# A change to a kernel

A Trainium2 kernel in raw Bass. Each change is traced through the code before it is run; then its result is given, and at the end why.

## The inputs

From the reference program:

~~~python
kernel_name = 'mk_hybrid_d2_jaxref_r8_174a96'
~~~

The reference program's inputs, by name, type and shape:

~~~text
L0_attn_a_x: float32 [2, 1024, 128]
L0_attn_a_Wq: float32 [1024, 128]
L0_attn_a_Wk: float32 [256, 128]
L0_attn_a_Wv: float32 [256, 128]
L0_attn_a_Wo: float32 [128, 1024]
L0_attn_a_qA: float32 [8, 128]
L0_attn_a_qB: float32 [1024, 8]
L0_attn_a_kA: float32 [8, 128]
L0_attn_a_kB: float32 [256, 8]
L0_attn_a_vA: float32 [8, 128]
L0_attn_a_vB: float32 [256, 8]
L0_attn_a_oA: float32 [8, 1024]
L0_attn_a_oB: float32 [128, 8]
L0_attn_b_Wq: float32 [128, 128]
L0_attn_b_bq: float32 [128]
L0_attn_b_Wk: float32 [128, 128]
L0_attn_b_bk: float32 [128]
L0_attn_b_Wv: float32 [128, 128]
L0_attn_b_bv: float32 [128]
L0_attn_b_Wo: float32 [128, 128]
L0_attn_b_bo: float32 [128]
L0_ffn_gate_query: float32 [16, 128]
L0_ffn_log_temp: float32 []
L0_ffn_w1: float32 [16, 128, 512]
L0_ffn_b1: float32 [16, 512]
L0_ffn_w2: float32 [16, 512, 128]
L0_ffn_b2: float32 [16, 128]
L1_attn_a_Wq: float32 [128, 128]
L1_attn_a_Wk: float32 [128, 128]
L1_attn_a_Wv: float32 [128, 128]
L1_attn_a_Wo: float32 [128, 128]
L1_attn_b_time_decay: float32 [128]
L1_attn_b_time_first: float32 [128]
L1_attn_b_time_mix_k: float32 [1, 1, 128]
L1_attn_b_time_mix_v: float32 [1, 1, 128]
L1_attn_b_time_mix_r: float32 [1, 1, 128]
L1_attn_b_W_key: float32 [128, 128]
L1_attn_b_W_value: float32 [128, 128]
L1_attn_b_W_receptance: float32 [128, 128]
L1_attn_b_W_output: float32 [128, 128]
L1_ffn_ln1_w: float32 [128]
L1_ffn_c_attn_w: float32 [128, 384]
L1_ffn_c_proj_w: float32 [128, 128]
L1_ffn_ln2_w: float32 [128]
L1_ffn_router_w: float32 [128, 8]
L1_ffn_w1: float32 [128, 2048]
L1_ffn_w2: float32 [2048, 128]
~~~

## The kernel

This version passes the check below. Parts that the changes do not touch are left out, as marked.

~~~python
from contextlib import ExitStack, contextmanager
import concourse.bass as bass
from concourse import mybir
import numpy as np
F32 = mybir.dt.float32
U32 = mybir.dt.uint32
BF16 = mybir.dt.bfloat16
F32R = mybir.dt.float32r
ALU = mybir.AluOpType
ACT = mybir.ActivationFunctionType
AX = mybir.AxisListType.X
P = 128
B, T = 2, 1024
NT = T // P
TT = B * NT
N = B * T
HALF = 512
MASKED = -1.0e30
NQ, NKV, HD, RANK = 16, 4, 64, 8
REP = NQ // NKV
LORA_SCALE = 16 / RANK
NH, HD8 = 16, 8
L0B_SCALE = 1.0 / np.sqrt(HD8 * 2.0) / 1.5
E0, DFF0, CAP, SINK = 16, 512, 32, 6
POOL_SLOTS = 3
LN_SERIES = 0.01
E1, F1, TOPK = 8, 256, 2
# ... lines 28 to 32 left out
    def sb(self, name, shape, dt=F32):
        self.names[name] = self.names.get(name, 0) + 1
        if self.names[name] > 1:
            name = f"{name}_{self.names[name]}"
        return self.ctx.enter_context(self.nc.sbuf_tensor(name, shape, dt))
# ... lines 38 to 43 left out
    S.nc.multi_engine_barrier(list(S.nc.engines), sems_to_clear=range(min(nums), max(nums) + 1))
# ... lines 45 to 56 left out
def layer_norm(S, src, loads=(), casts=()):
    with phase(S, 10) as (block, (dve_done, var_ready, std_ready, xn_ready, tp_ready, tp_read, src_landed, constants_landed, landed,
                                  cast)):
        if loads:
            @block.sync
            def _(sp):
                for n, (to, at) in enumerate(loads):
                    sp.dma_start(to, at).then_inc((src_landed, constants_landed, landed)[min(n, 2)], 16)
# ... lines 65 to 68 left out
        def _(dve):
# ... lines 70 to 86 left out
            for to, at in casts:
                dve.tensor_copy(to, at).then_inc(cast, 1)
# ... lines 89 to 109 left out
        self.chains, self.dst, self.bias, self.add_scale, self.rows = chains, dst, bias, add_scale, rows
        self.func, self.scale, self.row_bias = func, scale, row_bias
def products(S, units):
    on_dve = [u.add_scale is not None or u.row_bias is not None or (n % 2 == 0 and u.func is None) for n, u in enumerate(units)]
    before = [sum(on_dve[:n + 1]) for n in range(len(units))]
    def used(u):
        return max(sl.stop for sl, _ in u.chains)
    with phase(S, 3) as (block, (bank_ready, dve_read, act_read)):
        @block.tensor
        def _(pe):
            for n, u in enumerate(units):
                if n >= 4:
                    if on_dve[n - 4]:
                        pe.wait_ge(dve_read, before[n - 4])
                    else:
                        pe.wait_ge(act_read, n - 3 - before[n - 4])
# ... lines 126 to 130 left out
        def _(dve):
            for n, u in enumerate(units):
# ... lines 133 to 138 left out
                elif u.row_bias is not None:
                    dve.tensor_tensor(u.dst.rearrange("p (t c) -> p t c", c=P), bank.rearrange("p (t c) -> p t c", c=P),
                                      u.row_bias.unsqueeze(1).to_broadcast([P, HALF // P, P]), ALU.add).then_inc(dve_read, 1)
# ... lines 142 to 157 left out
def channel_units(S, w, dst, src=None, bias=None, func=None, scale=None):
# ... lines 159 to 161 left out
def token_units(S, w, dst, src=None, add_scale=None, bias=None):
    src = S.XTf if src is None else src
    units = []
# ... lines 165 to 169 left out
def passage(S, src, turn=None, pre=(), add=None, post=None, wcol=None, Y=None, to=None, loads=(), split=None):
    G, PS, eps = TT // 4, S.PS, 1e-5
    units = [u for g in range(G) for u in post[g]] if post else []
    per = len(units) // G
    widths = {}
    if split:
        parts, keys = split
        widths = {(g, n): min(HALF, w - g * HALF) for g in range(2) for n, w in enumerate((T, keys)) if w > g * HALF}
    on_dve = [u.row_bias is not None or n % per == per - 1 or divmod(n, per) in widths for n, u in enumerate(units)]
    before = [sum(on_dve[:n + 1]) for n in range(len(units))]
# ... lines 180 to 183 left out
    to = to or (lambda g: S.XTf[:, g * HALF:(g + 1) * HALF])
# ... lines 185 to 190 left out
    with phase(S, 19) as (block, (in_turned, in_copied, pre_ready, pre_read, stats_done, var_ready, std_ready, rstd_ready, y_done,
                                  xn_ready, tp_ready, tp_read, post_ready, dve_read, act_read, landed, part_done, rest_done,
                                  stored)):
        if loads or split:
            @block.sync
            def _(sp):
                for dst, at in loads:
                    sp.dma_start(dst, at).then_inc(landed, 16)
                for i in range(3 if split else 0):
                    for n, w in enumerate((T, keys)):
                        sp.wait_ge(part_done, max(part_no[g, n, i] for g in range(2) if (g, n) in widths))
                        for home in homes(S, 0, n, i, keys, True):
                            sp.dma_start(home.rearrange("d h t -> h d t"), parts[:, n, i, 0:w]).then_inc(stored, 16)
# ... lines 204 to 210 stand in the diff
                if g >= 2:
                    pe.wait_ge(in_copied, g - 1)
                for k in range(4):
                    m = pe.transpose(PS[:, g % 2, k * P:(k + 1) * P], turn[0][:, 4 * g + k, :], S.ident[:])
                m.then_inc(in_turned, 1)
            def first(g):
# ... lines 217 to 233 left out
            def last(g):
                pe.wait_ge(tp_read, g + 1)
                for n in range(per * g, per * (g + 1)):
                    if n >= 4:
                        if on_dve[n - 4]:
                            pe.wait_ge(dve_read, before[n - 4])
                        else:
                            pe.wait_ge(act_read, n - 3 - before[n - 4])
# ... lines 242 to 258 left out
        def _(act):
# ... lines 260 to 265 left out
            for g in range(G + 3):
# ... lines 267 to 272 left out
                if 0 <= g - 2 < G:
                    act.wait_ge(tp_ready, g - 1)
                    act.activation(to(g - 2), PS[:, g % 2, :], ACT.Copy, scale=1.0 if wcol is None else wcol).then_inc(tp_read, 1)
                if units and 0 <= g - 3 < G:
# ... lines 277 to 282 left out
                    for k, n, i in part_order if split else ():
                        if (k, i) in (((0, 0),), ((1, 0), (0, 1)), ((0, 2), (1, 1)), ((1, 2),))[g - 3]:
# ... lines 285 to 289 left out
                            else:
                                if i == 1:
                                    act.wait_ge(dve_read, before[per * k + n])
# ... lines 293 to 296 left out
        def _(dve):
# ... lines 298 to 327 left out
            for n, u in enumerate(units):
# ... lines 329 to 332 left out
                if on_dve[n]:
# ... lines 334 to 340 left out
                    elif u.row_bias is not None:
                        dve.tensor_tensor(u.dst.rearrange("p (t c) -> p t c", c=P), bank.rearrange("p (t c) -> p t c", c=P),
                                          u.row_bias.unsqueeze(1).to_broadcast([P, HALF // P, P]), ALU.add).then_inc(dve_read, 1)
                    else:
                        dve.tensor_copy(u.dst, bank).then_inc(dve_read, 1)
        @block.gpsimd
        def _(pool):
            for g in range(G if Y is not None else 0):
                pool.wait_ge(rstd_ready, g + 1)
# ... lines 350 to 363 stand in the diff
    out = []
    for side in range(2):
        js = range(4 * side, 4 * side + 4)
        for kt in range(nk(js[-1])):
            out.append((side, kt, P * next(n for n, j in enumerate(js) if nk(j) > kt)))
    return out
PBUFS, LAG = 4, 2
# ... lines 371 to 377 stand in the diff
    steps = [[] for _ in range(ng * nu + LAG + 5)]
    def spread(events, s0, n):
        for k, e in enumerate(events):
            steps[s0 + k * n // len(events)].append(e)
    if use_max:
        first, second = row_jobs(nk)
# ... lines 384 to 390 stand in the diff
                spread(jobs, s0, nu)
                steps[s0 + nu].append(whole)
            elif g >= lead:
                late = 2 if g == lead else -3
                spread(jobs, s0 + late, nu - 3 - late)
                steps[s0 + nu - 3].append(whole)
            elif second:
                rest = jobs[len(first):]
# ... lines 399 to 406 left out
    units = units_of(nk)
    for g in range(ng):
        for side in range(2):
# ... lines 410 to 413 left out
def four_heads(S, Q, K, V, AO, nk, tri, use_max, SLOTS):
    units, PS, nu, ng = units_of(nk), S.PS, len(units_of(nk)), B * NH // 4
    lead = 0 if not use_max else 2 if nu < 4 else 1
    steps = side_jobs(ng, nu, nk, use_max, lead)
    order = [e for events in steps for e in events]
    number = {e: n for n, e in enumerate(order)}
    turns = [e for e in order if e[0] == "turn"]
    turn_at = {e: k for k, e in enumerate(turns)}
# ... lines 422 to 428 stand in the diff
    part_width = (T, keys)
    chunks = [split_b(x)[:, 1, 0:w] for x, w in zip((Q, K), part_width)]
    def masked_units(U):
        return sum(meets(units[V % nu]) for V in range(U + 1))
    def meets(unit):
# ... lines 434 to 440 stand in the diff
        return HALF - units[U % nu][2] <= HALF // 2
    visits = [0]
    for U in range(total):
        visits.append(visits[-1] + (1 if narrow(U) else 2))
    with phase(S, 26) as (block, sems):
        (cols_ready, exp_done, masked, pv_done, evicted, job_ready, job_read, split_done, c_split, c_copied,
         summed, part_done, rest_done, zeroed, v_ready, ones_set, stored) = sems[:17]
        loaded, c_loaded, half_landed = sems[17:21], sems[21:25], sems[25]
        def spare(e, w):
            return PS[:, ring[number[e] % len(ring)], 0:w]
# ... lines 451 to 459 stand in the diff
                b, h0 = divmod(4 * g, NH)
                if g >= SLOTS:
# ... lines 462 to 491 stand in the diff
                        sp.wait_ge(part_done, 2 * i + n + 1)
                        for to in homes(S, 1, n, i, keys, use_max):
# ... lines 494 to 501 stand in the diff
                if e[1] < lead:
                    load_c(e)
                    if e[2] == (0,):
                        load_group(lead)
            for g in range(SLOTS if lead == 2 else 1 + sum(e[2] == (0,) for e in turns), SLOTS):
                load_group(g)
            store_batch()
            for g in range(ng):
# ... lines 510 to 514 left out
                if lead < 2 and g + SLOTS < ng:
                    load_group(g + SLOTS)
        @block.tensor
        def _(pe):
            def cols(U, h):
                (g, u), n = divmod(U, nu), visits[U] + h
                side, kt, c0 = units[u]
                if h == 0 and u == 0:
                    pe.wait_ge(loaded[g % SLOTS], per_group * (g // SLOTS + 1))
# ... lines 524 to 543 stand in the diff
                side, kt, c0 = units[u]
                b, h0 = divmod(4 * g, NH)
# ... lines 546 to 552 stand in the diff
                for i in range(4):
                    m = pe.matmul(PS[32 * i:32 * (i + 1), 7, c0:HALF], S.Vx[:, NT * b + kt, h0 + i, :],
                                  S.Pt[:, U % PBUFS, i, c0:HALF], start=kt == 0, stop=u == last_unit(units, side),
                                  skip_group_check=True)
                m.then_inc(pv_done, 1)
            def scores(e):
# ... lines 559 to 573 stand in the diff
                    if j == 3:
                        m = hide(bank[:, 3 * P:].unsqueeze(1))
                elif kind == "tail":
                    piece(i, j, 0, HALF, T, True)
                    m = hide(bank[:, 3 * P:].unsqueeze(1))
                elif kind == "three":
                    k0 = (j - 2) * P
                    piece(i, j, 0, k0, k0 + 3 * P, True)
# ... lines 582 to 611 left out
            for s, events in enumerate(steps):
                U = s - 1
# ... lines 614 to 625 left out
        def evict(eng, V):
            (g, u), side = divmod(V, nu), units[V % nu][0]
            if u == last_unit(units, side):
                out = 2 * g + side
                eng.wait_ge(pv_done, V + 1)
                if out >= 2:
                    eng.wait_ge(job_read, number["divide", (out - 2) // 2, out % 2] + 1)
# ... lines 633 to 637 left out
        def _(act):
            def parts(i):
                for n in range(2):
                    if i:
                        act.wait_ge(rest_done, 2 * (i - 1) + n + 1)
                    act.activation(S.parts[:, n, i, 0:part_width[n]], chunks[n], ACT.Copy).then_inc(part_done, 1)
            for s in range(1, total + LAG + 2):
                U = s - 1
                if use_max and U in second_batch:
                    parts(second_batch[U])
                for half in range(1 if U < total and narrow(U) else 2):
                    if U < total:
                        side, kt, c0 = units[U % nu]
                        if U >= PBUFS and half == 0:
                            act.wait_ge(pv_done, U - PBUFS + 1)
# ... lines 653 to 660 left out
                        act.activation(S.Pt[:, U % PBUFS, 2 * half:2 * half + 2, c0:HALF], PS[:, bank:bank + 2, c0:HALF], ACT.Exp).then_inc(exp_done, 1)
# ... lines 662 to 664 left out
        def _(pool):
# ... lines 666 to 668 left out
            for b in range(B):
                pool.tensor_copy(S.Vx[:, NT * b:NT * (b + 1), :, 0:HD8], V[:, b].rearrange("p t (h e) -> p t h e", e=HD8)).then_inc(v_ready, 1)
            for U in range(total):
                if use_max and U in second_batch:
                    i = second_batch[U]
                    for n in range(2 if i < 2 else 0):
                        pool.wait_ge(part_done, 2 * i + n + 1)
# ... lines 676 to 686 stand in the diff
            def split_shift(e):
                k, g, sides = turn_at[e], e[1], e[2]
                dve.wait_ge(job_read, last_rows[e] + 1)
                if 1 in sides and nk(NT - 1) > 1:
# ... lines 691 to 699 stand in the diff
                dve.tensor_copy(out[:, 2], x).then_inc(c_split, 1)
            for s, events in enumerate(steps):
                V = s - 1 - LAG
                if not use_max and 0 <= V < total:
                    evict(dve, V)
                if not use_max and s - 1 in second_batch:
# ... lines 706 to 714 left out
                for e in events:
                    n, (what, g, job) = number[e], e
                    if what == "rows":
                        kind, heads, j = job
                        i = heads[0]
                        dve.wait_ge(job_ready, n + 1)
                        best = S.nmax[:, g % 2]
                        if kind == "full":
                            scores, out = spare(e, HALF), best[:, i, j:j + 1]
                        elif kind == "tail":
                            scores, out = spare(e, HALF), best[:, i, 11:12]
                        elif kind == "three":
                            at = j if j < 4 else j + 4
                            scores, out = spare(e, 3 * P), best[:, i, at:at + 1]
# ... lines 729 to 735 stand in the diff
                        for t in turns:
                            if last_rows[t] == n:
                                split_shift(t)
                    elif what == "turn":
                        k = turn_at[e]
                        dve.wait_ge(job_ready, n + 1)
                        if k >= 2:
                            dve.wait_ge(c_loaded[turns[k - 2][1] % SLOTS], c_landed(turns[k - 2]))
                        dve.tensor_copy(S.ct[0:48 * len(job), k % 2, :], c_psum(e)).then_inc(c_copied, 1)
                        dve.wait_ge(c_copied, k + 1)
                        dve.sem_inc(job_read, 1)
                    else:
# ... lines 748 to 752 left out
                        dve.reciprocal(inv, bank[:, :, :, HD8]).then_inc(summed, 1)
                        dve.wait_ge(summed, out + 1)
                        t0 = NT * b + 4 * side
                        dve.tensor_tensor(AO[:, t0:t0 + 4, HD8 * h0:HD8 * (h0 + 4)].rearrange("p t (i d) -> p t i d", d=HD8),
                                          bank[:, :, :, 0:HD8], inv.unsqueeze(3).to_broadcast([P, 4, 4, HD8]),
                                          ALU.mult).then_inc(job_read, 1)
def narrow_attention(S, Q, K, V, nk, tri, use_max):
# ... lines 760 to 766 stand in the diff
        AO = K.rearrange("p (t c) -> p t c", c=P)
        four_heads(S, Q, K, V.rearrange("p (b t c) -> p b t c", b=B, c=P), AO, nk, tri, use_max, SLOTS)
        S.ctx = outer
    return AO, Q
# ... lines 771 to 775 left out
def wide_jobs():
    rope = [[("rope", w, u) for u in range(6)] for w in range(WINDOWS)] + [[None] * 6]
    total, at = WINDOWS * STEPS, {-1: [("lora", 0, 0)] + rope[0][:3]}
    for w in range(WINDOWS):
        (u3, u4, u5), (n0, n1, n2, n3) = rope[w][3:], rope[w + 1][:4]
        value, out = ("value", w + 1) if w + 1 < WINDOWS else None, [("out", w - 1, i) for i in range(2)]
        if w == 0:
            jobs = {1: u3, 5: ("value", 0), 6: value, 7: u4, 11: u5, 15: n0, 19: n1, 23: n2, 27: n3, 31: ("lora", 0, 1)}
        elif w % 2:
            jobs = {1: u4, 5: u5, 9: ("lora", w // B + 1, 0) if value else None, 11: n0, 15: value, 16: out[0], 17: out[1],
                    19: n1, 23: n2, 27: n3}
        else:
            jobs = {1: u4, 5: u5, 9: n0, 13: value, 15: out[0], 17: out[1], 19: n1, 23: n2, 27: n3, 31: ("lora", w // B, 1)}
# ... lines 789 to 793 left out
def wide_heads(S, D, R):
    PS, total, x = S.PS, WINDOWS * STEPS, split_b(S.XTf)
    at = wide_jobs()
    order = [job for s in sorted(at) for job in at[s]]
    number, step_of = {job: n for n, job in enumerate(order)}, {job: s for s in at for job in at[s]}
    lead = len(at[-1])
    units = [job[1:3] for job in order if job[0] == "rope"]
# ... lines 801 to 818 left out
    def targets(u):
# ... lines 820 to 823 left out
        halves, h0 = (slice(0, HD), slice(HD, P)), REP * b + k // 2 * 2 - 2
        return [(halves[i], R.Qw[halves[i], h0 + i, n], R.Qw[halves[1 - i], h0 + i, n]) for i in range(2)]
    def low_parts(u):
        return sum(len(targets(n)) for n in range(u + 1))
# ... lines 828 to 832 left out
    with phase(S, 18) as (block, (rows_ready, max_done, exp_done, inv_done, pool_normed, act_normed, turned, act_copied,
                                  dve_copied, pv_done, o_read, job_ready, job_read, summed, hi_done, lo_done,
                                  w_loaded, o_loaded)):
        def scores(s):
            return PS[:, 2 * (s % 2):2 * (s % 2) + 2, :].rearrange("p a c -> p (a c)")
        @block.sync
        def _(sp):
            for g in range(1, NKV):
# ... lines 841 to 844 left out
                sp.wait_ge(job_ready, number["out", 2 * g - 1, 1] + 1)
# ... lines 846 to 848 left out
        def _(pe):
            def spare(job):
                n, bank = number[job], bank_of(job)
                before = [m for m in range(n) if bank_of(order[m]) == bank]
                if before:
                    pe.wait_ge(job_read, before[-1] + 1)
                if job[0] == "lora":
                    _, g, part = job
                    if g:
                        pe.wait_ge(*((o_loaded, 32 * g) if part else (w_loaded, 32 * g)))
                    if part == 0:
                        for i, (c0, c1) in enumerate(((0, 256), (256, 384), (384, 448))):
                            m = pe.matmul(PS[:, bank, c0:c1], R.la[:, i, :], R.lb[:, c0:c1], start=True, stop=True)
                    else:
                        for i in range(2):
                            m = pe.matmul(PS[:, bank, i * P:(i + 1) * P], R.oa[:, i * P:(i + 1) * P], R.ob[:], start=True, stop=True)
                elif job[0] == "rope":
                    pe.wait_ge(job_read, number["lora", job[1] // B, 0] + 1)
                    m = pe.matmul(PS[:, bank, :], columns(job), x[:, job[1] % B, job[2] % 2 * HALF:(job[2] % 2 + 1) * HALF],
                                  start=True, stop=True)
                elif job[0] == "value":
                    for k in range(NT):
                        m = pe.matmul(PS[:, bank, k * HD:(k + 1) * HD], x[:, job[1] % B, k * P:(k + 1) * P], R.W[:, 384:448],
                                      start=True, stop=True)
                else:
                    _, w, part = job
                    pe.wait_ge(job_read, number["lora", w // B, 1] + 1)
                    pe.wait_ge(o_read, 4 * (w + 1))
                    for k in range(4):
                        for i in range(2):
                            m = pe.matmul(PS[:, bank, k * P:(k + 1) * P], R.OT[:, i, (4 * part + k) * P:(4 * part + k + 1) * P],
                                          R.wo[:, i, :], start=i == 0, stop=i == 1)
                m.then_inc(job_ready, 1)
            for s in range(-1, total + NT + LATE + 3):
# ... lines 883 to 910 left out
                for v in (t - 2, t - 1) if 0 < t <= total and t % 2 == 0 else ():
# ... lines 912 to 914 left out
                    if v % STEPS == 0:
                        pe.wait_ge(job_read, number["value", v // STEPS] + 1)
# ... lines 917 to 926 left out
        def _(act):
            def high(u):
                act.wait_ge(summed, u + 1)
                for rows, hi, lo in targets(u):
                    ins = act.activation(hi, R.t_cos[rows, u % 3, :], ACT.Copy)
# ... lines 932 to 957 left out
        def _(dve):
            def turn_part(job, blocks):
                u = unit_no[job[1:]]
                for i in blocks:
                    src, to = slice(32 * i, 32 * i + 32), slice(32 * (i ^ 1), 32 * (i ^ 1) + 32)
                    ins = dve.scalar_tensor_tensor(R.t_sin[to, u % 3, :], PS[src, bank_of(job), :], scale_of(job),
                                                   R.sinT[src, job[2] % 2 * HALF:(job[2] % 2 + 1) * HALF], ALU.mult, ALU.mult)
                return ins
            def read(job):
                bank = bank_of(job)
                dve.wait_ge(job_ready, number[job] + 1)
                if job[0] == "lora":
# ... lines 970 to 973 left out
                    ins = dve.scalar_tensor_tensor(dst, PS[:, bank, 0:(448, 256)[part]], LORA_SCALE, dst, ALU.mult, ALU.add)
# ... lines 975 to 982 left out
                elif job[0] == "value":
                    ins = dve.tensor_copy(R.V[:, job[1] % B, :, :].rearrange("p t c -> p (t c)"), PS[:, bank, :])
                else:
# ... lines 986 to 988 left out
                    ins = dve.scalar_tensor_tensor(dst, PS[:, bank, :], 1.0, dst, ALU.mult, ALU.add)
# ... lines 990 to 1042 left out
        self.V = S.sb("l0a_v", [P, B, NT, HD])
# ... lines 1044 to 1054 left out
def attention_l0a(S, D, loads, casts):
    with ExitStack() as ctx:
        outer, S.ctx = S.ctx, ctx
        R = Wide(S)
        layer_norm(S, S.X, casts=casts, loads=loads[:2] + [
            (R.W[:], D["l0a_w"][0]), (R.lb[:], D["l0a_lb"][0]), (R.la[:], D["l0a_la"]), (R.cosT[:], D["rope_cos"]),
            (R.sinT[:], D["rope_sin"]), (R.wo[:], D["l0a_wo"][0]), (R.oa[:], D["l0a_oa"][0]), (R.ob[:], D["l0a_ob"])] + loads[2:])
        wide_heads(S, D, R)
        S.ctx = outer
def moe_l0(S, D, post, keys=None):
    with ExitStack() as ctx:
        outer, S.ctx = S.ctx, ctx
        tA, dA = S.sb("snk_t", [P, NT, B * E0]), S.sb("snk_d", [P, NT, B * E0])
        R = B * E0
# ... lines 1069 to 1073 left out
        IB = S.sb("idx_b", [P, R * CAP])
        diag = S.sb("diag_tmp", [P, 2, P])
# ... lines 1076 to 1089 left out
        PS = S.PS
# ... lines 1091 to 1258 left out
        with phase(S, 6) as (block, (up_ready, up_read, turned, gelu_done, eo_ready, eo_read)):
            @block.tensor
            def _(pe):
# ... lines 1262 to 1278 left out
                def down(q):
# ... lines 1280 to 1282 left out
                    for b in range(B):
                        for f in range(4):
                            for i in range(4):
                                c0 = B * CAP * (i % 2) + CAP * b
                                m = pe.matmul(PS[CAP * i:CAP * (i + 1), 4 + q % 2, b * P:(b + 1) * P],
                                              H[:, (2 * q + i // 2) % 4, f, c0:c0 + CAP], W2[:, 4 * q + i, f, :], start=f == 0, stop=f == 3,
                                              skip_group_check=True)
# ... lines 1290 to 1330 left out
        units = []
# ... lines 1332 to 1338 left out
        parts = W2.rearrange("p e f c -> p (e f c)").bitcast(BF16)[:, 0:2 * 3 * T].rearrange("p (n i t) -> p n i t", n=2, i=3)
        passage(S, S.X, pre=units, post=post, split=keys and (parts, keys))
        S.ctx = outer
def attention_l0b(S, D):
    with ExitStack() as ctx:
        outer, S.ctx = S.ctx, ctx
        Q, K, V = S.qkv
# ... lines 1346 to 1349 left out
        with ExitStack() as S.ctx:
            sq = S.sb("l0b_sq", [P, 4, NT, P])
            norm, half_bo = S.sb("l0b_norm", [P, 4, NT, NH]), S.sb("l0b_half_bo", [P, P])
            parts = S.sb("l0b_parts", [P, 2, 3, T], BF16)
# ... lines 1354 to 1356 left out
            with phase(S, 13) as (block, (squared, summed, rooted, inverse, done, divided, turned, copied, halved, part_done,
# ... lines 1358 to 1383 left out
                def _(dve):
# ... lines 1385 to 1390 left out
                    for c, (x, out) in enumerate(chunks):
# ... lines 1392 to 1396 left out
                        heads = x.rearrange("p t (h e) -> p t h e", e=HD8)
# ... lines 1398 to 1400 left out
                    for i in range(2):
                        dve.wait_ge(part_done, part_no[1, i])
                        keys = chunks[1][1]
# ... lines 1404 to 1422 left out
        S.ctx = ctx
        turn = narrow_attention(S, Q, K, V, lambda j: j + 1, "diag", False)
        passage(S, S.X, turn=turn, pre=token_units(S, w["o"], S.X, src=turn[1], add_scale=0.5))
        S.ctx = outer
def channel_qkv(S, q, k, v):
    Q, K, V = S.qkv
    return by_group(channel_units(S, q, Q, scale=HD8 ** -0.5), channel_units(S, k, K),
                    token_units(S, v, V.rearrange("p (t c) -> p t c", c=P)))
# ... lines 1431 to 1435 left out
def enter_l1(S, turn, pre):
    w = S.w["c_attn"]
    with ExitStack() as ctx:
        outer, S.ctx = S.ctx, ctx
        parts = S.sb("first_parts", [P, 2, 3, T], BF16)
        passage(S, S.X, turn=turn, pre=pre, Y=S.Y, wcol=S.ln1[:], post=channel_qkv(S, *(w[:, i * P:(i + 1) * P] for i in range(3))),
                split=(parts, T))
        S.ctx = outer
def block_l1(S, D):
    with ExitStack() as ctx:
        outer, S.ctx = S.ctx, ctx
        turn = narrow_attention(S, *S.qkv, lambda j: j + 1, "diag", True)
        pairs = E1 // 2
# ... lines 1449 to 1451 left out
        passage(S, S.Y, turn=turn, pre=token_units(S, S.w["c_proj"], S.Y, src=turn[1], add_scale=1.0), wcol=S.ln2[:], loads=loads)
        moe_l1(S, W1, W2, S.Y)
        S.ctx = outer
def moe_l1(S, W1, W2, Y):
# ... lines 1456 to 1460 left out
    PS = S.PS
    psr = PS[:, 7, 0:TT * E1].rearrange("p (t e) -> p t e", e=E1)
    with phase(S, 8) as (block, (routed, shifted, exped, done, h_ready, gelu_done, y_ready, y_read)):
# ... lines 1464 to 1507 left out
        def _(dve):
# ... lines 1509 to 1513 left out
            dve.tensor_tensor(lo[:], psr, wide(mx[:].unsqueeze(2)), ALU.subtract).then_inc(shifted, 1)
# ... lines 1515 to 1542 left out
def rwkv(S, D):
    with ExitStack() as ctx:
        outer, S.ctx = S.ctx, ctx
# ... lines 1546 to 1553 left out
        passage(S, S.X, add=S.Y, to=lambda g: Xs[:, g // 2, 1 + g % 2 * HALF:1 + (g % 2 + 1) * HALF])
# ... lines 1555 to 1639 left out
                        for c in range(B):
                            act.wait_ge(r_ready, c + 1)
                            act.activation(gate[:, c], banks(0, c), ACT.Sigmoid).then_inc(gated, 1)
        enter_l1(S, None, token_units(S, S.w["rwkv"]["o"], S.X, src=out.rearrange("p b t -> p (b t)"), add_scale=1.0))
# ... lines 1644 to 1651 stand in the diff
        S = Stage(nc, ctx)
        S.X, S.XN = S.sb("x_res", [P, TT, P]), S.sb("x_norm", [P, TT, P])
        S.XTf = S.sb("x_norm_t", [P, N])
        S.stats, S.mv, S.rstd = S.sb("ln_stats", [P, TT, 6]), S.sb("ln_mv", [P, TT, 2]), S.sb("ln_rstd", [P, 2, TT])
        S.PS = ctx.enter_context(nc.psum_tensor("psum_banks", [P, 8, HALF], F32))
        packed, c0, at = S.sb("packed", [P, sum(w for _, w in PACKED)]), 0, {}
        for name, w in PACKED:
            at[name], c0 = packed[:, c0:c0 + w], c0 + w
# ... lines 1660 to 1680 stand in the diff
        attention_l0b(S, D)
        enter_l1(S, *attention_l1a(S, D))
        block_l1(S, D)
        rwkv(S, D)
        block_l1(S, D)
        with phase(S, 2) as (block, (added, stored)):
# ... lines 1687 to 1692 left out
            def _(sp):
                for g in range(4):
                    four = slice(4 * g, 4 * g + 4)
                    sp.wait_ge(added, g + 1)
                    sp.dma_start(out.rearrange(by_token, p=P)[:, four, :], S.X[:, four, :]).then_inc(stored, 16)
                sp.wait_ge(stored, 16 * 4)
def layouts(i):
    f = np.float32
    D = {"x": i["L0_attn_a_x"].reshape(N, P)}
    tr = np.transpose
# ... lines 1703 to 1707 left out
    def per_group(q, k, v):
        return np.stack([np.concatenate([tr(q[c[0]]), tr(k[c[1]]), tr(v[c[2]])], axis=1) for c in cols])
# ... lines 1710 to 1718 left out
        D[n] = tr(i[src]) if src else i["L1_ffn_c_proj_w"]
# ... lines 1720 to 1722 left out
    D["ln1"], D["ln2"] = i["L1_ffn_ln1_w"].reshape(P, 1), i["L1_ffn_ln2_w"].reshape(P, 1)
    D["tmix"] = np.stack([i[f"L1_attn_b_time_mix_{x}"].reshape(P) for x in "kvr"], axis=1)
    D["tdecay"], D["tfirst"] = i["L1_attn_b_time_decay"].reshape(P, 1), i["L1_attn_b_time_first"].reshape(P, 1)
    D["l0f_w1"] = i["L0_ffn_w1"].reshape(4, 4, P, DFF0)
    D["l0f_w2"] = i["L0_ffn_w2"].reshape(4, 4, DFF0, P)
    D["l0f_b1"] = i["L0_ffn_b1"]
    D["l0f_b2"] = i["L0_ffn_b2"].reshape(4, 4, P)
# ... lines 1730 to 1737 stand in the diff
    inv = (f(1) / np.power(f(10000.0), np.arange(0, HD, 2, dtype=f) / f(HD))).astype(f)
    ang = np.arange(T, dtype=f)[:, None] * inv[None, :]
    c, s = tr(np.cos(ang)), tr(np.sin(ang))
    D["rope_cos"], D["rope_sin"] = np.concatenate([c] * 4), np.concatenate([s, -s] * 2)
    D["packed"] = np.concatenate([D.pop(n) for n, w in PACKED], axis=1)
    return {n: np.ascontiguousarray(a) for n, a in D.items()}
# ... lines 1744 to 1748 left out
    D = {n: nc.dram_tensor(f"in_{n}", a.shape, mybir.dt.from_np(a.dtype), kind="ExternalInput").ap()
         for n, a in arrays.items()}
# ... lines 1751 to 1754 left out
~~~

## The check

Each version is built for the chip and then run in the instruction-level simulator with its race detector on. The run must end, and the outputs must be finite and agree with the reference within bounds. A version can fail by a data race, a semaphore race, a deadlock, NaN or inf, wrong values, a read of memory that it has not written, or a refusal by the build. The simulator fills memory that was never written with NaN and refuses most reads of bytes that still belong to an earlier tile.

## Change 1, to the kernel above

~~~diff
--- before.py
+++ after.py
@@ -204,7 +204,7 @@
                 if loads:
                     sp.wait_ge(landed, 16 * len(loads))
                 if split:
-                    sp.wait_ge(stored, 16 * 6)
+                    sp.wait_ge(stored, 16 * 9)
         @block.tensor
         def _(pe):
             def turn_in(g):
@@ -350,14 +350,11 @@
                 for t in range(4 * g, 4 * g + 4):
                     pool.tensor_scalar(Y[:, t, :], src[:, t, :], S.mv[:, t, 0:1], S.rstd[:, 0, t:t + 1],
                                        ALU.subtract, ALU.mult).then_inc(y_done, 1)
-def short_keys(S, b, keys):
-    return S.k_parts[b, :, :, 0:NH * keys].rearrange("d j (h t) -> d j h t", t=keys)
 def homes(S, b, n, i, keys, use_max):
     if n == 0:
         return [S.q_parts[b, i]]
-    if use_max:
-        return [short_keys(S, b, keys)[:, i]]
-    return [S.k_eight[b, c] for c in ((0, 1, 2), (3, 4, 5), (6, 7))[i]]
+    copies = ((0, 1, 2), (3, 4), (5,)) if use_max else ((0, 1, 2), (3, 4, 5), (6, 7))
+    return [S.k_eight[b, c, :, :, 0:keys] for c in copies[i]]
 def by_group(*lists):
     return list(zip(*lists))
 def units_of(nk):
@@ -371,7 +368,7 @@
 def row_jobs(nk):
     if nk(NT - 1) == 1:
         return [("window", (i,), side) for side in range(2) for i in range(4)], []
-    return ([("quads", (a, a + 1), 0) for a in (0, 2)] + [("pairs", (i,), 1) for i in range(4)]
+    return ([("quads", (a, a + 2), 0) for a in (0, 1)] + [("pairs", (i,), 1) for i in range(4)]
             + [(kind, (i,), j) for kind, j in (("three", 2), ("full", 3)) for i in range(4)],
             [(kind, (i,), j) for kind, j in (("full", 4), ("full", 5), ("three", 6), ("full", 6), ("full", 7), ("tail", 7)) for i in range(4)])
 def side_jobs(ng, nu, nk, use_max, lead):
@@ -384,7 +381,7 @@
         for g in range(ng):
             jobs = [("rows", g, job) for job in first + second]
             if g == 0:
-                jobs = sorted(jobs[:len(first)], key=lambda e: e[2][1][0] >= 2) + jobs[len(first):]
+                jobs = sorted(jobs[:len(first)], key=lambda e: e[2][1][-1] >= 2) + jobs[len(first):]
             whole = ("turn", g, (0, 1))
             s0 = 1 + (g - lead) * nu
             if g >= lead and not second:
@@ -422,7 +419,9 @@
     first, second = row_jobs(nk)
     last_rows = {e: number["rows", e[1], (second if second and e[2][-1] else first)[-1]] for e in turns}
     pairs, ring = (2, (4, 5, 6)) if use_max else (3, (6,))
-    rows_of_stack, per_group, per_batch = (75, 64, 96) if use_max else (64, 128, 176)
+    products_of, rows_of_stack, per_batch = (48, 51, 144) if use_max else (64, 64, 176)
+    parts_of_q = ((0, 3), (24, 2), (40, 1)) if use_max else ((0, 3), (24, 3), (48, 2))
+    per_group = 16 * 2 * (1 + len(parts_of_q))
     keys = P * nk(NT - 1)
     total = ng * nu
     second_batch = {(0, 1, 2)[i] if nu < 4 else (1, 4, 7)[i]: i for i in range(3)}
@@ -434,7 +433,7 @@
         side, kt, _ = unit
         return tri == "window" or 4 * side <= kt < 4 * side + 4
     def transfers_of_c(e):
-        return 1 if len(e[2]) == 2 else 4
+        return 2 if len(e[2]) == 2 else 4
     def c_landed(e):
         return 16 * sum(transfers_of_c(f) for f in turns[:turn_at[e] + 1] if f[1] % SLOTS == e[1] % SLOTS)
     def narrow(U):
@@ -451,9 +450,9 @@
         def c_psum(e):
             return spare(e, 64)[0:48 * len(e[2]), :].bitcast(BF16)
         def slot(g, i):
-            return 4 * (g % SLOTS) + i if use_max else 2 * (g % SLOTS) + i // 2
-        def stack(i):
-            return slice(0, rows_of_stack) if use_max else slice(64 * (i % 2), 64 * (i % 2) + rows_of_stack)
+            return 2 * (g % SLOTS) + i // 2
+        def stack(i, rows=rows_of_stack):
+            return slice(64 * (i % 2), 64 * (i % 2) + rows)
         @block.sync
         def _(sp):
             def load_group(g):
@@ -462,30 +461,28 @@
                     sp.wait_ge(cols_ready, visits[nu * (g - SLOTS + 1)])
                 if b:
                     sp.wait_ge(stored, per_batch)
-                at = slice(slot(g, 0), slot(g, 3) + 1)
-                for i in range(0 if use_max else 2):
-                    heads = slice(h0 + i, h0 + i + 3, 2)
-                    sp.dma_start(S.Kst[stack(i), at, :],
-                                 S.k_eight[b, :, :, heads, 0:keys].rearrange("c d h t -> (c d) h t")).then_inc(loaded[g % SLOTS], 16)
-                    for r0, parts in ((0, 3), (24, 3), (48, 2)):
-                        sp.dma_start(S.Qst[64 * i + r0:64 * i + r0 + HD8 * parts, at, :],
-                                     S.q_parts[b, 0:parts, :, heads, :].rearrange("j d h t -> (j d) h t")).then_inc(loaded[g % SLOTS], 16)
-                for i0, i1 in () if not use_max else ((0, 2), (2, 4)) if g == 0 else ((0, 4),):
+                for i0, i1 in ((0, 2), (2, 4)) if use_max and g == 0 else ((0, 4),):
                     landing = half_landed if i1 == 2 else loaded[g % SLOTS]
-                    at, heads = slice(slot(g, i0), slot(g, i1 - 1) + 1), slice(h0 + i0, h0 + i1)
-                    k_rows = short_keys(S, b, keys)[:, :, heads, :].rearrange("d j h t -> (d j) h t")
-                    q_rows = S.q_parts[b, :, :, heads, :].rearrange("j d h t -> (j d) h t")
-                    for copy in range(3):
-                        sp.dma_start(S.Kst[24 * copy:24 * (copy + 1), at, :], k_rows).then_inc(landing, 16)
-                    sp.dma_start(S.Qst[0:72, at, :], q_rows.unsqueeze(1).to_broadcast([24, 3, i1 - i0, T])).then_inc(landing, 16)
+                    at = slice(slot(g, i0), slot(g, i1 - 1) + 1)
+                    for i in range(2):
+                        heads = slice(h0 + i0 + i, h0 + i1, 2)
+                        sp.dma_start(S.Kst[stack(i, products_of), at, :],
+                                     S.k_eight[b, 0:products_of // HD8, :, heads, 0:keys].rearrange("c d h t -> (c d) h t")).then_inc(landing, 16)
+                        for r0, parts in parts_of_q:
+                            sp.dma_start(S.Qst[64 * i + r0:64 * i + r0 + HD8 * parts, at, :],
+                                         S.q_parts[b, 0:parts, :, heads, :].rearrange("j d h t -> (j d) h t")).then_inc(landing, 16)
             def load_c(e):
                 k, g, sides = turn_at[e], e[1], e[2]
                 sp.wait_ge(c_copied, k + 1)
                 at, to = slice(slot(g, 0), slot(g, 3) + 1), slice(HALF * sides[0], HALF * (sides[-1] + 1))
                 if len(sides) == 2:
-                    sp.dma_start(S.Qst[72:75, at, to], S.ct[0:96, k % 2, :]).then_inc(c_loaded[g % SLOTS], 16)
-                for i in range(4 if len(sides) == 1 else 0):
-                    sp.dma_start(S.Qst[72:75, slot(g, i), to], S.ct[12 * i:12 * (i + 1), k % 2, :]).then_inc(c_loaded[g % SLOTS], 16)
+                    for i in range(2):
+                        sp.dma_start(S.Qst[64 * i + products_of:64 * i + rows_of_stack, at, to],
+                                     S.ct[48 * i:48 * (i + 1), k % 2, :]).then_inc(c_loaded[g % SLOTS], 16)
+                for n in range(4 if len(sides) == 1 else 0):
+                    i = n // 2 + 2 * (n % 2)
+                    sp.dma_start(S.Qst[64 * (i % 2) + products_of:64 * (i % 2) + rows_of_stack, slot(g, i), to],
+                                 S.ct[12 * n:12 * (n + 1), k % 2, :]).then_inc(c_loaded[g % SLOTS], 16)
             def store_batch():
                 for i in range(3):
                     for n in range(2):
@@ -494,8 +491,9 @@
                             sp.dma_start(to.rearrange("d h t -> h d t"), S.parts[:, n, i, 0:part_width[n]]).then_inc(stored, 16)
             load_group(0)
             if use_max:
-                for row in range(72, 75):
-                    sp.dma_start(S.Kst[row:row + 1, :, :], S.ones_b[0:4 * SLOTS * keys // P, :]).then_inc(ones_set, 16)
+                for i in range(2):
+                    sp.dma_start(S.Kst[64 * i + products_of:64 * i + rows_of_stack, :, :].rearrange("p s (n c) -> p (s n) c", c=P),
+                                 S.ones_b[0:3, :].unsqueeze(1).to_broadcast([3, 2 * SLOTS * keys // P, P])).then_inc(ones_set, 16)
             for g in range(1, SLOTS if lead == 2 else 1):
                 load_group(g)
             for e in turns:
@@ -524,20 +522,15 @@
                 if h == 0 and use_max and kt == 0:
                     pe.wait_ge(c_loaded[g % SLOTS], c_landed(next(e for e in turns if e[1] == g and side in e[2])))
                     if U == 0:
-                        pe.wait_ge(ones_set, 48)
+                        pe.wait_ge(ones_set, 32)
                 if n >= pairs:
                     pe.wait_ge(exp_done, n - pairs + 1)
-                masks = use_max and meets(units[u])
-                c1 = HALF if tri == "window" else c0 + P
                 for i in range(2 * h, 4 if narrow(U) else 2 * h + 2):
                     bank = 2 * (n % pairs) + i % 2
                     to = slice(i // 2 * (HALF - c0), (i // 2 + 1) * (HALF - c0)) if narrow(U) else slice(c0, HALF)
                     m = pe.matmul(PS[:, bank, to], S.Kst[stack(i), slot(g, i), kt * P:(kt + 1) * P],
-                                  S.Qst[stack(i), slot(g, i), side * HALF + c0:(side + 1) * HALF], start=True, stop=not masks,
+                                  S.Qst[stack(i), slot(g, i), side * HALF + c0:(side + 1) * HALF], start=True, stop=True,
                                   skip_group_check=True)
-                    if masks:
-                        m = pe.matmul(PS[:, bank, to.start:to.start + c1 - c0], S.ident_b[:], S.tri_k[:, 0:c1 - c0], start=False,
-                                      stop=True, skip_group_check=True)
                 m.then_inc(cols_ready, 1)
             def values(U):
                 g, u = divmod(U, nu)
@@ -546,7 +539,7 @@
                 pe.wait_ge(exp_done, visits[U + 1])
                 if u == 0 and h0 == 0:
                     pe.wait_ge(v_ready, b + 1)
-                if not use_max and meets(units[u]):
+                if meets(units[u]):
                     pe.wait_ge(masked, masked_units(U))
                 if kt == 0 and U:
                     pe.wait_ge(evicted, 2 * g + side)
@@ -559,15 +552,19 @@
                 _, g, (kind, heads, j) = e
                 if number[e] == 0:
                     pe.wait_ge(half_landed, per_group)
-                elif order[number[e] - 1][:2] != ("rows", g) or (g == 0 and heads[0] == 2):
+                elif order[number[e] - 1][:2] != ("rows", g) or (g == 0 and heads[-1] >= 2):
                     pe.wait_ge(loaded[g % SLOTS], per_group * (g // SLOTS + 1))
                 bank = spare(e, HALF)
                 def piece(i, jq, at, k0, k1, first):
-                    return pe.matmul(bank[:, at:at + k1 - k0], S.Qst[0:72, slot(g, i), jq * P:(jq + 1) * P],
-                                     S.Kst[0:72, slot(g, i), k0:k1], start=first, stop=False, skip_group_check=True)
+                    rows = stack(i, products_of)
+                    return pe.matmul(bank[:, at:at + k1 - k0], S.Qst[rows, slot(g, i), jq * P:(jq + 1) * P],
+                                     S.Kst[rows, slot(g, i), k0:k1], start=first, stop=False, skip_group_check=True)
                 def hide(out):
-                    return pe.matmul(out, S.ident_b[:], S.tri_q[:].unsqueeze(1).to_broadcast([P, out.shape[1], P]), start=False,
-                                     stop=True, skip_group_check=True)
+                    rows = stack(heads[0], 64)
+                    for r in range(2):
+                        ins = pe.matmul(out, S.before[rows, r, :], S.behind[rows, r, :].unsqueeze(1).to_broadcast([64, out.shape[1], P]),
+                                        start=False, stop=r == 1, skip_group_check=True)
+                    return ins
                 i = heads[0]
                 if kind == "full":
                     m = piece(i, j, 0, 0, HALF, True)
@@ -676,11 +673,12 @@
                         x = chunks[n]
                         pool.tensor_tensor(x, x, S.parts[:, n, i, 0:part_width[n]], ALU.subtract).then_inc(rest_done, 1)
                 side, kt, c0 = units[U % nu]
-                if not use_max and meets(units[U % nu]):
+                if meets(units[U % nu]):
                     pool.wait_ge(exp_done, visits[U + 1])
-                    block_of = S.Pt[:, U % PBUFS, :, c0:c0 + P]
-                    pool.affine_select(block_of, block_of, pattern=[[0, 4], [1, P]], compare_op=ALU.is_ge, fill=0.0, base=0,
-                                       channel_multiplier=-1).then_inc(masked, 1)
+                    blocks = 4 if tri == "window" else 1
+                    block_of = S.Pt[:, U % PBUFS, :, c0:c0 + blocks * P].rearrange("p i (n c) -> p i n c", c=P)
+                    pool.affine_select(block_of, block_of, pattern=[[0, 4], [0, blocks], [1, P]], compare_op=ALU.is_ge, fill=0.0,
+                                       base=0, channel_multiplier=-1).then_inc(masked, 1)
         @block.vector
         def _(dve):
             own = Chain(dve, split_done)
@@ -691,9 +689,10 @@
                     later = S.nmax[:, g % 2, :, 4:8]
                     own.link(dve.tensor_tensor(later, later, S.nmax[:, g % 2, :, 8:12], ALU.min))
                 x = S.nmax[:, g % 2, :, 4 * sides[0]:4 * sides[-1] + 4]
+                x = x.rearrange("p (k i) j -> p i k j", i=2)
                 out = S.cs[:, k % 2, 0:48 * len(sides)]
-                out = (out.rearrange("p (a i j) -> p a i j", a=3, i=4) if len(sides) == 2
-                       else out.rearrange("p (i a j) -> p a i j", a=3, i=4))
+                out = (out.rearrange("p (i a k j) -> p a i k j", i=2, a=3, k=2) if len(sides) == 2
+                       else out.rearrange("p (i k a j) -> p a i k j", i=2, a=3, k=2))
                 for a in range(2):
                     own.link(dve.tensor_copy(out[:, a], x))
                     own.link(dve.tensor_tensor(x, x, out[:, a], ALU.subtract))
@@ -729,7 +728,7 @@
                         elif kind == "pairs":
                             scores, out = spare(e, HALF).rearrange("p (n k) -> p n k", n=2), best[:, i, 1:10:8]
                         elif kind == "quads":
-                            scores, out = spare(e, HALF).rearrange("p (m n k) -> p m n k", m=2, n=2), best[:, i:i + 2, 0:9:8]
+                            scores, out = spare(e, HALF).rearrange("p (m n k) -> p m n k", m=2, n=2), best[:, i:i + 3:2, 0:9:8]
                         else:
                             scores, out = spare(e, HALF).rearrange("p (n k) -> p n k", n=4), best[:, i, 4 * j:4 * j + 4]
                         dve.tensor_reduce(out, scores, AX, ALU.max, negate=True).then_inc(job_read, 1)
@@ -760,7 +759,7 @@
     with ExitStack() as ctx:
         outer, S.ctx = S.ctx, ctx
         SLOTS = 4 if len(units_of(nk)) < 4 else 3
-        S.Qst, S.Kst = S.sb("q_stack", [P, 4 * SLOTS, T], BF16), S.sb("k_stack", [P, 4 * SLOTS, P * nk(NT - 1)], BF16)
+        S.Qst, S.Kst = S.sb("q_stack", [P, 2 * SLOTS, T], BF16), S.sb("k_stack", [P, 2 * SLOTS, P * nk(NT - 1)], BF16)
         S.Vx, S.parts = S.sb("v_ones", [P, TT, NH, 32]), S.sb("parts", [P, 2, 3, T], BF16)
         S.Pt, S.Oc, S.rinv = S.sb("probs", [P, PBUFS, 4, HALF]), S.sb("o_sum", [P, 2, HALF]), S.sb("sum_inv", [P, 2, 4, 4])
         S.nmax, S.cs, S.ct = S.sb("neg_max4", [P, 2, 4, 12]), S.sb("c_split4", [P, 2, 96], BF16), S.sb("c_turned4", [P, 2, P], BF16)
@@ -1644,8 +1643,8 @@
         S.ctx = outer
 SQUARES = ["l0b_q", "l0b_k", "l0b_v", "l0b_o", "l1a_q", "l1a_k", "l1a_v", "l1a_o", "c_proj",
            "rw_k", "rw_v", "rw_r", "rw_o"]
-PACKED = [(n, P) for n in SQUARES + ["ident", "hidden", "hidden_t", "group", "ones"]] + [
-    ("c_attn", 3 * P), ("router", E1), ("gq", E0), ("ln1", 1), ("ln2", 1), ("tmix", 3),
+PACKED = [(n, P) for n in SQUARES + ["ident", "group", "ones"]] + [
+    ("before", 2 * P), ("behind", 2 * P), ("c_attn", 3 * P), ("router", E1), ("gq", E0), ("ln1", 1), ("ln2", 1), ("tmix", 3),
     ("tdecay", 1), ("tfirst", 1), ("iota", T), ("tokid", NT)]
 def program(nc, D, out):
     with ExitStack() as ctx:
@@ -1660,21 +1659,20 @@
         S.ident, S.group, S.ones, S.iota, S.tokid = (at[x] for x in ("ident", "group", "ones", "iota", "tokid"))
         S.ln1, S.ln2, S.tmix, S.tdecay, S.tfirst = (at[x] for x in ("ln1", "ln2", "tmix", "tdecay", "tfirst"))
         S.gq = at["gq"]
-        S.ident_b, S.ones_b, S.tri_q = (S.sb(x, [P, P], BF16) for x in ("ident_b", "ones_b", "tri_q"))
-        S.tri_k = S.sb("tri_k", [P, HALF], BF16)
+        S.ident_b, S.ones_b = (S.sb(x, [P, P], BF16) for x in ("ident_b", "ones_b"))
+        S.before, S.behind = (S.sb(x, [P, 2, P], BF16) for x in ("before", "behind"))
         S.w = {"L0_attn_b": {x: at[f"l0b_{x}"] for x in "qkvo"}, "L1_attn_a": {x: at[f"l1a_{x}"] for x in "qkvo"},
                "c_attn": at["c_attn"], "c_proj": at["c_proj"], "router": at["router"],
                "rwkv": {x: at[f"rw_{x}"] for x in "kvro"}}
         S.b_rows = S.sb("b_rows", [P, 4, P])
         S.ltemp = S.sb("ltemp", [P, 1])
         S.q_parts = nc.dram_tensor("q_parts", (B, 3, HD8, NH, T), BF16).ap()
-        S.k_parts = nc.dram_tensor("k_parts", (B, HD8, 3, NH * T), BF16).ap()
         S.k_eight = nc.dram_tensor("k_eight", (B, 8, HD8, NH, T), BF16).ap()
         by_token = "(t p) c -> p t c"
         attention_l0a(S, D, [(S.X[:], D["x"].rearrange(by_token, p=P)), (packed[:], D["packed"]),
                              (S.b_rows[:], D["b_rows"].to_broadcast([P, 4, P])), (S.ltemp[:], D["ltemp"].to_broadcast([P, 1]))],
-                      [(S.ident_b[:], S.ident[:]), (S.ones_b[:], S.ones[:]), (S.tri_q[:], at["hidden"]),
-                       (S.tri_k.rearrange("p (r q) -> p r q", q=P), at["hidden_t"].unsqueeze(1).to_broadcast([P, 4, P]))])
+                      [(S.ident_b[:], S.ident[:]), (S.ones_b[:], S.ones[:]),
+                       (S.before.rearrange("p r q -> p (r q)"), at["before"]), (S.behind.rearrange("p r q -> p (r q)"), at["behind"])])
         S.QKV, S.Y = S.sb("qkv", [P, 3 * N]), S.sb("l1f_y", [P, TT, P])
         S.qkv = [S.QKV[:, i * N:(i + 1) * N] for i in range(3)]
         layer_norm(S, S.X)
@@ -1730,8 +1728,9 @@
     D["l1f_w1"] = tr(i["L1_ffn_w1"].reshape(P, E1 // 2, 2 * F1), (1, 0, 2))
     D["l1f_w2"] = i["L1_ffn_w2"].reshape(E1 // 2, 2 * F1, P)
     D["ident"], D["ones"] = np.eye(P, dtype=f), np.ones((P, P), f)
-    hidden = np.where(np.arange(P)[None, :] > np.arange(P)[:, None], f(MASKED), f(0))
-    D["hidden"], D["hidden_t"] = hidden, np.ascontiguousarray(tr(hidden))
+    edge = (np.arange(P)[:, None] % 64 + 64 * np.arange(2)[None, :] + 1)[:, :, None]
+    D["before"] = (np.arange(P) < edge).astype(f).reshape(P, 2 * P)
+    D["behind"] = np.where(np.arange(P) >= edge, f(MASKED), f(0)).reshape(P, 2 * P)
     D["group"] = np.kron(np.eye(NH, dtype=f), np.ones((HD8, HD8), f))
     D["iota"] = np.tile(np.arange(T, dtype=f), (P, 1))
     D["tokid"] = (np.arange(P)[:, None] + P * np.arange(NT)[None, :]).astype(f)
~~~

### Trace

1. Hunks, in order.
 - `passage` end wait: `stored` 96 → 144.
 - `homes`: K parts go to `k_eight[b, c, :, :, 0:keys]`; `short_keys` is removed.
 - `row_jobs`, `side_jobs`: quads pair heads (a, a+2); the sort key is `[-1]`.
 - Constants: 48 product rows, stack 51, `per_batch` 144, `parts_of_q`, `per_group`; `transfers_of_c` becomes 2.
 - `slot`/`stack`: two heads per slot, at partitions 0 and 64.
 - `load_group`, `load_c` and the ones rows are rewritten.
 - PE: the mask matmul leaves `cols`; `values` waits `masked` in both modes, for units that meet; `piece` takes 48 rows; `hide` becomes two 64-row matmuls.
 - Pool: `affine_select` runs in both modes, with a block dimension.
 - DVE: `cs` layout, quads output.
 - Setup: `Qst`/`Kst` halved; `before`/`behind` replace `hidden`, `tri_q`, `tri_k`; `k_parts` is gone.

2. Are the stores counted right? With `use_max`, `homes` gives one Q home for each of three parts, and 3, 2, 1 K homes. That is 3+6 = 9 DMAs, 144, matching both the `passage` wait and `per_batch`. Without it, 3+3+3+2 = 11 gives 176. For the window, K width is `keys` = 128 on both sides of the store. The hidden l0b store also calls or may call `homes`, whose `keys` argument now matters in that mode; that call is left out.

3. Do the rows pair correctly? K copies 0,1,2 hold part 0; 3,4 part 1; 5 part 2. Q rows 0–23 hold parts 0,1,2; rows 24–39 parts 0,1; rows 40–47 part 0. The products are k0(q0,q1,q2), k1(q0,q1), k2q0: the six largest of nine. Those dropped (k1q2, k2q1, k2q2) sit near fp32 rounding. Copies 0–5 are all stored before being read, and the read takes `0:products_of // HD8` = 0:6. Every byte read has a writer.

4. Load counts. A group issues 2·(1+3) = 8 DMAs, so `per_group` = 128. For g=0, `(0,2)` puts head 0 at slot 0 rows 0+, head 1 at rows 64+, with 128 on `half_landed`. `(2,4)` puts heads 2 and 3 in slot 1 and 128 on `loaded[0]`. The g=SLOTS load brings `loaded[0]` to 256, which its wait asks for. A middle group, g=1 with 3 slots: heads slice(4,8,2) = 4,6 and slice(5,8,2) = 5,7 go to slots 2:4. Counts agree.

5. Can a job read heads 2 or 3 on `half_landed` alone? Sorting g=0 on `heads[-1] >= 2` puts pairs(0) first and both quads after heads 0/1's jobs. Quads (0,2) has heads[-1]=2, so it takes the `loaded` wait. The last first-batch job is still ("full",(3,),3), so `last_rows` still names the end.

6. Is the c layout consistent? Whole turn: x is [P, i=2, k=2, j=8] with head 2k+i; `cs` columns are (i a k j), 48 per i. `ct[48i:48i+48]` is 48×128 = 6144 elements ordered (a,k,j,q); the destination is 3 rows × 2 slots × 1024 = 6144 in the same order. Single side: columns (i k a j), 12 per block n = 2i+k. Heads for n=0..3 are `n // 2 + 2 * (n % 2)` = 0,2,1,3, equal to 2k+i. The DVE operands have three free dimensions, as does the closing `AO` multiply. Transfers are 2 or 4, matching `c_landed`: for slot 0 on the diagonal path 64, 128, then 160 for g=3.

7. Ones rows: two DMAs write Kst rows 48–50 and 112–114. Destination (s n) is 6·8 = 48 blocks on the diagonal path, source [3,48,128]; for the window 8·1 = 8. `ones_set` reaches 32, the new wait. Later K loads write only 48 rows of each half, so the ones persist.

8. Do different row tiles write one PSUM bank at once? The Trainium skill's PSUM page makes that a collision. In `cols`, the bank is `2 * (n % pairs) + i % 2`, so heads 0,2 (rows 0–50) use one bank and 1,3 (rows 64–114) the other, narrow visits included. Quads in one spare bank are (0,2) or (1,3), a single row half. `hide` uses `stack(heads[0], 64)`, the same half; a 128-row identity would have spanned both. Spare-bank reuse between jobs rests on `job_read`, whose PE wait is left out but untouched.

9. Does the two-term mask hide exactly k>q? `edge` runs over 1..128 through (row%64, r). `before` is q<edge, `behind` is MASKED for k>=edge. Their sum is MASKED·(number of edges in (q,k]): zero for k≤q, at least 1e30 in size above, at most 1.27e32, finite in fp32. Both matmuls have start=False, so they add where the pieces set bits. Both stop flags lie in one group. `before` and `behind` are cast from `packed` with four casts, as many as earlier. Widths 2P match the reshaped arrays; no visible line still names `tri_q`, `hidden` or `short_keys`.

10. PE quads code is left out. It must take its second head from `heads`, not i+1. The DVE line now writes `best[:, i:i + 3:2, 0:9:8]`, i.e. [P,2,2], matching the [2,2,128] reduction. The PE side cannot be settled from the printed lines.

11. Is P masked before PV? ACT exp increments `exp_done`; Pool waits visits[U+1], selects, increments `masked`; PE waits `masked_units(U)`. The diagonal block starts at c0. For the window, meets is always true and four blocks are covered with step 0, so the condition q−k≥0 repeats in each block. This keeps the set of pairs the old `tri_k` did. The Pt view has free dims 4, blocks, 128. ACT's reuse waits pv_done, which follows the mask.

12. Does Pool's new wait deadlock against the split work? Window: at U=0 Pool subtracts part 0 and then masks U=0, whose exp follows ACT's parts(0). ACT at U=1 needs rest_done 2, given before Pool's mask. At U=2 ACT needs Pool's U=1 subtraction, which needs exp 0 and ACT's parts(1) at U=1. Diagonal: ACT at U=4 needs Pool's U=1 subtraction; at U=7 Pool's U=4, after masks 0–3, whose exps are already issued. No cycle.

13. Could exp overflow where the mask was additive before? A future key's score less the row maximum must pass about 88 to give inf. `affine_select` replaces such an element by 0.0 rather than multiplying, so PV stays clean; an inf on the way would depend on input magnitudes, which are not printed.

14. Does `k_eight` reuse race? Batch 1 is read only after `stored` reaches `per_batch`; batch 0 is written in an earlier phase that ends on its `stored` wait, as `q_parts` is already reused. Space shrinks: both stacks halve while `packed` grows 1 KiB.

15. Weighing: all visible counts, layouts and orders close. What remains is possible only: an inf before masking, the unseen quads code and the l0b `homes` call. The riskiest new access is the two row halves writing PSUM, closed by `bank = 2 * (n % pairs) + i % 2` and by quads (a, a+2). The forecast is a pass.

Verdict before the run: it passes the check (chance of passing: 77 in 100).

### Result

The version produced NaN or inf.

~~~text
NonfiniteError: dt.float32@psum_banks_set:[[4096, 128], [1, 1024]]_acted has 1534 nonfinite elements, 1.17034912109375%
~~~

## Trying a fix

Step 13 found it. `[1, 1024]` is two 512-column banks read by ACT's `Exp` with `c0` 0; `1534` of 131072 is the printed 1.17 percent. `affine_select` acts after `Exp`, so `cols` must add the mask first, within each head's row half.

~~~diff
--- before.py
+++ after.py
@@ -529,7 +529,14 @@
                     bank = 2 * (n % pairs) + i % 2
                     to = slice(i // 2 * (HALF - c0), (i // 2 + 1) * (HALF - c0)) if narrow(U) else slice(c0, HALF)
+                    masks = use_max and meets(units[u])
                     m = pe.matmul(PS[:, bank, to], S.Kst[stack(i), slot(g, i), kt * P:(kt + 1) * P],
-                                  S.Qst[stack(i), slot(g, i), side * HALF + c0:(side + 1) * HALF], start=True, stop=True,
+                                  S.Qst[stack(i), slot(g, i), side * HALF + c0:(side + 1) * HALF], start=True, stop=not masks,
                                   skip_group_check=True)
+                    if masks:
+                        blocks, rows = 4 if tri == "window" else 1, stack(i, 64)
+                        area = PS[:, bank, to.start:to.start + blocks * P].rearrange("p (n c) -> p n c", c=P)
+                        for r in range(2):
+                            m = pe.matmul(area, S.behind[rows, r, :], S.before[rows, r, :].unsqueeze(1).to_broadcast([64, blocks, P]),
+                                          start=False, stop=r == 1, skip_group_check=True)
                 m.then_inc(cols_ready, 1)
             def values(U):
~~~

With `behind` stationary and `before` moving, each key row k gets MASKED times the edges in (q,k], nothing for k<=q, so `Exp` gives 0 on future keys. The bank keeps one 64-row half, no tile grows, and `cols_ready` is still raised once, by the last matmul. Pool's select stays, now a repeat on zeros. What weighs against it is a fault that the early stop hid, such as the left-out quads code or the Pool order. Chance of passing: 85 in 100.

The patched version passed the check.

The run passes with the mask added before `Exp` in both `use_max` paths; it does not show which path overflowed. The "`c0` 0" in the text before the patch is only likely: a narrow visit at `c0` 256 also fills two banks. The patch cures the fault and gives up mask-free score products. Pool's select and the `masked` wait stay under `use_max`, redundant there. The patched version was not run on a chip.

## Why change 1 failed

The run stopped on nonfinite values at the activation over two score banks, although a later select would have replaced them. `hide` keeps hidden keys out of the row maximum, so a visible score less it is at most about 0, but a hidden one has no bound, and above about 88.7 exp exceeds fp32. Before the change, `S.tri_k`, added under `use_max and meets(units[u])`, protected `Exp`.

On a chip, probably harmless (not run): by the code, `fill=0.0` selects by index and replaces exactly the hidden elements before `pv_done` work reads them.

The trace in hindsight. Step 13 reached the cause and let it go: "an inf on the way would depend on input magnitudes, which are not printed". Step 15 then ranked it as merely possible. What was underweighted is that the check rejects NaN or inf as such, so step 13's "PV stays clean" could not close it.

The printed code gave strong hints. `use_max` exists beside a path without it, with three-part splits to carry the maxima, which suggests scores too large for a bare exp. Row 0 of each window block has a maximum over one key, so 127 hidden scores go unbounded. The old kernel used the Pool cut only where no maximum was taken.

Step 11 proved that the set of pairs is kept, which is true, but it did not weigh that the cut had moved behind `Exp`. The recounted figures of steps 2, 4, 7 and 9 (144 and 176, 128, 48 and 8, 1.27e32) hold. Step 6's 64, 128, 160 assumes the turn order for slot 0, part of which is left out. Step 10's open question about the quads code raised no fault in the patched version's run.

To carry over. When a change moves a mask from before an exp to after it while the row maximum covers only visible keys, bound the hidden scores less that maximum. A later select hides the inf from the output but not from a check on intermediate values.
